# A change to a kernel

A Trainium2 kernel in raw Bass. Each change is traced through the code before it is run; then its result is given, and at the end why.

## The inputs

The reference program's inputs, by name, type and shape:

~~~text
x: float32 [128, 32, 128]
ctx_1024: float32 [128, 257, 128]
fside_BxS2_0: float32 [128, 257]
itok_BxS2_0_99: int32 [128, 257]
mask_1x1xSxS2_fk1: float32 [1, 1, 32, 257]
L0_xattn_Wq: float32 [128, 128]
L0_xattn_bq: float32 [128]
L0_xattn_Wk: float32 [128, 128]
L0_xattn_bk: float32 [128]
L0_xattn_Wv: float32 [128, 128]
L0_xattn_bv: float32 [128]
L0_xattn_Wo: float32 [128, 128]
L0_xattn_bo: float32 [128]
L0_attn_time_decay: float32 [128]
L0_attn_time_first: float32 [128]
L0_attn_key_w: float32 [128, 128]
L0_attn_value_w: float32 [128, 128]
L0_attn_recep_w: float32 [128, 128]
L0_attn_out_w: float32 [128, 128]
L0_ffn_gate_w: float32 [128, 24]
L0_ffn_gate_b: float32 [24]
L0_ffn_w1: float32 [24, 128, 512]
L0_ffn_b1: float32 [24, 512]
L0_ffn_w2: float32 [24, 512, 128]
L0_ffn_b2: float32 [24, 128]
L1_xattn_wq_w: float32 [128, 128]
L1_xattn_wq_b: float32 [128]
L1_xattn_wk_w: float32 [128, 128]
L1_xattn_wk_b: float32 [128]
L1_xattn_wv_w: float32 [128, 128]
L1_xattn_wv_b: float32 [128]
L1_xattn_dense_w: float32 [128, 128]
L1_xattn_dense_b: float32 [128]
L1_attn_Wq: float32 [128, 512]
L1_attn_Wkv: float32 [128, 1024]
L1_attn_Wo: float32 [512, 128]
L1_attn_bo: float32 [128]
L1_attn_rel_emb: float32 [32, 8]
L1_ffn_W_exp: float32 [128, 512]
L1_ffn_b_exp: float32 [512]
L1_ffn_up_weights: float32 [9, 256, 2, 2]
L1_ffn_up_bias: float32 [512]
L1_ffn_down_weights: float32 [9, 256, 2, 2]
L1_ffn_W_con: float32 [512, 128]
L1_ffn_b_con: float32 [128]
L1_ffn_down_bias: float32 [128]
L2_xattn_wq: float32 [128, 128]
L2_xattn_bq: float32 [128]
L2_xattn_wk: float32 [128, 128]
L2_xattn_bk: float32 [128]
L2_xattn_wv: float32 [128, 128]
L2_xattn_bv: float32 [128]
L2_xattn_wo: float32 [128, 128]
L2_xattn_bo: float32 [128]
L2_attn_segment_pos: int32 [8, 512]
L2_attn_a_param: float32 [128]
L2_attn_ig_w: float32 [8, 16, 16]
L2_attn_ig_b: float32 [8, 16]
L2_attn_ag_w: float32 [8, 16, 16]
L2_attn_ag_b: float32 [8, 16]
L2_ffn_Wr: float32 [128, 8]
L2_ffn_W1: float32 [8, 128, 512]
L2_ffn_b1: float32 [8, 512]
L2_ffn_W2: float32 [8, 512, 128]
L2_ffn_b2: float32 [8, 128]
L2_ffn_fw1: float32 [128, 512]
L2_ffn_fb1: float32 [512]
L2_ffn_fw2: float32 [512, 128]
L2_ffn_fb2: float32 [128]
L3_xattn_Wq: float32 [128, 128]
L3_xattn_Wk: float32 [128, 128]
L3_xattn_Wv: float32 [128, 128]
L3_xattn_Wo: float32 [128, 128]
L3_xattn_bo: float32 [128]
L3_attn_in_proj_w: float32 [384, 128]
L3_attn_in_proj_b: float32 [384]
L3_attn_out_proj_w: float32 [128, 128]
L3_attn_out_proj_b: float32 [128]
L3_ffn_gate_w: float32 [8, 128]
L3_ffn_expert_w1: float32 [8, 128, 256]
L3_ffn_expert_w2: float32 [8, 256, 128]
L3_ffn_ln_gamma: float32 [128]
L3_ffn_ln_beta: float32 [128]
~~~

## The kernel

This version passes the check below. Parts that the changes do not touch are left out, as marked.

~~~python
from contextlib import ExitStack
import concourse.bass as bass
from concourse import mybir
F32 = mybir.dt.float32
I32 = mybir.dt.int32
ACT = mybir.ActivationFunctionType
ALU = mybir.AluOpType
AX = mybir.AxisListType
P = 128
NB = 128
S = 32
KEYS = 257
# ... lines 13 to 16 left out
GROUPS = TILES // GT
# ... lines 18 to 44 left out
SIGNALS = ["dve_passed", "pe_passed", "act_passed", "dve_step", "act_step", "pool_step",
           "var_ready", "rstd_ready", "stat_ready", "xn_ready", "xd_ready", "xnT_psum", "xnT_ready",
           "proj_psum0", "proj_psum1", "proj_psum2", "proj_done0", "proj_done1", "proj_done2",
           "q_built", "v_turned", "v_built", "scores", "centred", "exp_ready", "sums_ready", "probs_ready", "pT_ready",
           "av_psum", "heads_ready", "y_psum", "x_added",
           "kv_psum", "k_psum", "k_ready", "v_ready", "s_summed", "exp_done", "pT_psum", "a_ready",
           "o_ready", "pb_ready", "pl_psum", "pl_ready", "pT2_psum", "pT2_ready",
# ... lines 52 to 55 left out
        self.sem, self.base, self.unit = sem, base, unit
# ... lines 57 to 100 left out
def program(nc, T, out):
    with ExitStack() as ctx:
# ... lines 103 to 105 left out
        B = [ctx.enter_context(nc.psum_tensor(f"bank{i}", [P, 512], F32)) for i in range(8)]
        X = sb("X", [P, TILES, P])
# ... lines 108 to 136 left out
        with ExitStack() as c1, nc.Block() as block:
# ... lines 138 to 142 left out
            def _(sp):
                sp.dma_start(V[:], T["vecs"]).then_inc(vecs_loaded.sem, 16)
                for dst, src in ((X, xt), (C, T["consts"])):
# ... lines 146 to 165 left out
            def _(dve):
# ... lines 167 to 193 left out
                st_.link(dve.tensor_copy(decay[:, :, 1:S], ex[:, 2, 0:S - 1].unsqueeze(1).to_broadcast([P, 16, S - 1])))
# ... lines 195 to 201 left out
        def norm(add_back=False, XN=None, fetch=None, jobs=(), gates=()):
            with ExitStack() as c2:
# ... lines 204 to 234 left out
                def _(dve):
                    st_ = Steps(dve, sig, "dve_step")
                    st_.count(dve.memset(nhalf[:], -0.5))
                    for h in range(2):
                        hs = slice(h * HT, (h + 1) * HT)
                        for t in range(h * HT, (h + 1) * HT):
                            st_.count(dve.bn_stats(st[:, t:t + 1, :], X[:, t:t + 1, :]))
# ... lines 242 to 256 left out
                    for k in range(GROUPS):
                        if NA + k < GROUPS:
                            for j in range(GT):
                                t = (NA + k) * GT + j
                                ins = dve.tensor_scalar(xn[:, t, :], X[:, t, :], mean[:, t:t + 1], rstd[:, t:t + 1],
# ... lines 262 to 271 left out
                    if add_back:
                        for g in range(GROUPS):
                            wait_normed(dve, g)
                            xg = X[:, g * GT:(g + 1) * GT, :]
# ... lines 276 to 278 left out
                def _(act):
                    for k in range(GROUPS + 3):
                        if k < NA:
                            act.wait_ge(*stat_ready(1 if k < GROUPS // 2 else 2))
                            for t in range(k * GT, (k + 1) * GT):
                                ins = act.activation(xn[:, t, :], X[:, t, :], ACT.Identity, bias=nmr[:, t:t + 1], scale=rstd[:, t:t + 1])
# ... lines 285 to 313 left out
        def project(jobs):
            psum = [sig(f"proj_psum{j}", 8) for j in range(len(jobs))]
            done = [sig(f"proj_done{j}", 8) for j in range(len(jobs))]
            with nc.Block() as block:
                @block.tensor
                def _(pe):
                    with pe.Fori(0, GROUPS // 2) as i:
                        for q in range(2):
                            g = i * 2 + q
                            for j, (dst, wt, src, bias, scale) in enumerate(jobs):
                                pe.wait_ge(*done[j](g - 1))
                                pe.matmul(B[2 * j + q][:], wt, src[:, bass.ds(g * GW, GW)],
                                          start=True, stop=True).then_inc(psum[j].sem, 1)
                @block.vector
                def _(dve):
                    with dve.Fori(0, GROUPS // 2) as i:
                        for q in range(2):
                            g = i * 2 + q
                            for j in (0, 2):
                                if j < len(jobs):
                                    dst, wt, src, bias, scale = jobs[j]
                                    dve.wait_ge(*psum[j](g + 1))
                                    dve.tensor_scalar(dst[:, bass.ds(g * GW, GW)], B[2 * j + q][:], bias, scale,
                                                      ALU.add, ALU.mult).then_inc(done[j].sem, 1)
                if len(jobs) > 1:
                    assert jobs[1][4] == 1.0
                    @block.scalar
                    def _(act):
                        with act.Fori(0, GROUPS // 2) as i:
                            for q in range(2):
                                g = i * 2 + q
                                act.wait_ge(*psum[1](g + 1))
                                act.activation(jobs[1][0][:, bass.ds(g * GW, GW)], B[2 + q][:], ACT.Identity,
                                               bias=jobs[1][3]).then_inc(done[1].sem, 1)
        def attn16(name, src, bv, bo, causal):
            with ExitStack() as c2:
# ... lines 350 to 368 left out
                pT_ready, av_psum = sig("pT_ready", 32), sig("av_psum", 32)
                heads_ready, y_psum, x_added = sig("heads_ready", 32), sig("y_psum", 32), sig("x_added", 32)
# ... lines 371 to 373 left out
                N = TILES
                def masked(eng, dst, srcap, mask):
                    return eng.tensor_tensor(dst, srcap.unsqueeze(2).to_broadcast([P, BPT, 4, S]),
                                             mask.unsqueeze(1).unsqueeze(3).to_broadcast([P, BPT, 4, S]), ALU.mult)
# ... lines 378 to 382 left out
                def _(pool):
                    def stages(t, q, ok):
                        pool.wait_ge(*scores(t - 1))
                        tok = bass.ds(t * P, P)
# ... lines 387 to 395 left out
                def _(pe):
                    def stages(t, q, ok):
# ... lines 398 to 411 left out
                        if ok(u):
                            pe.wait_ge(*pT_ready(u + 1))
# ... lines 414 to 421 left out
                        if ok(u):
                            pe.wait_ge(*heads_ready(u + 1))
                            pe.wait_ge(*x_added(u - 1))
# ... lines 425 to 428 left out
                            ins.then_inc(y_psum.sem, 1)
                    run(pe, stages, 2)
                @block.scalar
                def _(act):
                    def stages(t, q, ok):
# ... lines 434 to 437 left out
                        if ok(u):
# ... lines 439 to 441 left out
                            act.wait_ge(*y_psum(u - 1))
# ... lines 443 to 448 left out
                def _(dve):
# ... lines 450 to 456 left out
                    def turn(t, q):
                        dve.wait_ge(*v_built(t - 1))
                        dve.transpose(vt[:, q, :], VT[:, bass.ds(t * P, P)]).then_inc(v_turned.sem, 1)
                    def stages(t, q, ok):
                        if ok(t):
# ... lines 462 to 465 left out
                            st_.link(dve.tensor_reduce(mx[:, q, :], sv, AX.X, ALU.max))
                            dve.tensor_tensor(sv, sv, mx[:, q, :].unsqueeze(2).to_broadcast([P, 16, S]),
                                              ALU.subtract).then_inc(centred.sem, 1)
                        u, z = t - 3, 1 - q
                        if ok(u):
                            dve.wait_ge(*y_psum(u + 1))
                            xt_ = X[:, bass.ds(u, 1), :]
                            dve.tensor_tensor(xt_, xt_, B[4 + z][:, 0:P].unsqueeze(1), ALU.add).then_inc(x_added.sem, 1)
                        if ok(t + 1):
                            turn(t + 1, 1 - q)
                        if ok(t):
                            dve.wait_ge(*exp_ready(t + 1))
                            sv = SB[t % 4][:].rearrange("p (g k) -> p g k", k=S)
                            st_.link(dve.tensor_reduce(sm[:, q, :], sv, AX.X, ALU.add))
                            st_.link(dve.reciprocal(sm[:, q, :], sm[:, q, :]))
                            dve.tensor_tensor(e[:, q, :].rearrange("p (g k) -> p g k", k=S), sv,
                                              sm[:, q, :].unsqueeze(2).to_broadcast([P, 16, S]), ALU.mult).then_inc(e_normed.sem, 1)
                            dve.wait_ge(*e_normed(t + 1))
                            dve.wait_ge(*av_psum(t - 1))
                            dve.transpose(pt[:, q, :], e[:, q, :]).then_inc(pT_ready.sem, 1)
                    run(dve, stages, 3)
                    st_.close()
        def rwkv():
            with ExitStack() as c2:
# ... lines 490 to 497 left out
                y_psum, x_added = sig("y_psum", 8), sig("x_added", 8)
                block = c2.enter_context(nc.Block())
                def per_batch(ap, n):
                    return ap.unsqueeze(1).to_broadcast([P, 16, n])
                @block.vector
                def _(dve):
# ... lines 504 to 506 left out
                    for k in range(GROUPS + 1):
                        g, q = k, k % 2
                        if g < GROUPS:
# ... lines 510 to 514 left out
                            dve.wait_ge(*y_psum(g - 1))
# ... lines 516 to 520 left out
                        if g >= 0:
                            dve.wait_ge(*y_psum(g + 1))
                            xg = X[:, g * GT:(g + 1) * GT, :]
                            dve.tensor_tensor(xg, xg, B[g % 2][:].rearrange("p (t d) -> p t d", t=GT), ALU.add).then_inc(x_added.sem, 1)
                    st_.close()
                @block.tensor
                def _(pe):
                    for g in range(GROUPS):
                        q = g % 2
                        pe.wait_ge(*scan_ready(g + 1))
                        pe.wait_ge(*x_added(g - 1))
# ... lines 532 to 534 left out
                        ins.then_inc(y_psum.sem, 1)
        def rglru():
            with ExitStack() as c2:
# ... lines 538 to 547 left out
                scan_ready, y_psum, x_added = sig("scan_ready", 8), sig("y_psum", 8), sig("x_added", 8)
# ... lines 549 to 556 left out
                def _(act):
# ... lines 558 to 563 left out
                    for g in range(GROUPS):
# ... lines 565 to 567 left out
                        act.wait_ge(*y_psum(g - 1))
# ... lines 569 to 571 left out
                def _(dve):
# ... lines 573 to 581 left out
                    for k in range(GROUPS + 1):
# ... lines 583 to 594 left out
                        if g >= 0:
                            dve.wait_ge(*y_psum(g + 1))
                            xg = X[:, g * GT:(g + 1) * GT, :]
                            dve.tensor_tensor(xg, xg, B[g % 2][:].rearrange("p (t d) -> p t d", t=GT), ALU.add).then_inc(x_added.sem, 1)
                    st_.close()
                @block.tensor
                def _(pe):
                    for g in range(GROUPS):
                        q = g % 2
                        pe.wait_ge(*scan_ready(g + 1))
                        pe.wait_ge(*x_added(g - 1))
                        for j in range(GT):
                            ins = pe.transpose(B[q][:, j * P:(j + 1) * P], p[:, q, j * P:(j + 1) * P], ident)
                        ins.then_inc(y_psum.sem, 1)
        def gate_logits(G, E, gw, bias_row):
            with ExitStack() as c2:
# ... lines 611 to 624 left out
                def _(dve):
                    st_ = Steps(dve, sig, "dve_step")
                    for h in range(2):
# ... lines 628 to 632 left out
                        if bias_row is not None:
                            st_.count(dve.tensor_tensor(g, lg, bias[:].unsqueeze(1).to_broadcast([P, HT_, E]), ALU.add))
# ... lines 635 to 638 left out
        def bc(ap, E):
            return ap.unsqueeze(2).to_broadcast([P, TILES, E])
        def pick(st_, dve, G, m, hot, E, tmp):
            rev = const("rev")[:, 0:E].unsqueeze(1).to_broadcast([P, TILES, E])
            st_.link(dve.tensor_reduce(m[:], G, AX.X, ALU.max))
            st_.link(dve.tensor_tensor(hot, G, bc(m[:], E), ALU.is_equal))
            st_.link(dve.tensor_tensor(hot, hot, rev, ALU.mult))
            st_.link(dve.tensor_reduce(tmp[:], hot, AX.X, ALU.max))
            st_.link(dve.tensor_tensor(hot, hot, bc(tmp[:], E), ALU.is_equal))
        def route(kind, E, gw, bias_row, chosen):
            with ExitStack() as c2:
# ... lines 650 to 676 left out
                def _(dve):
# ... lines 678 to 691 left out
                    else:
                        st_.link(dve.tensor_reduce(m1[:], G[:], AX.X, ALU.max))
                        dve.tensor_tensor(G[:], G[:], bc(m1[:], E), ALU.subtract).then_inc(a_done.sem, 1)
                        dve.wait_ge(*b_done(1))
                        st_.link(dve.tensor_reduce(m1[:], G[:], AX.X, ALU.add))
# ... lines 697 to 704 left out
                    if kind == "capacity":
# ... lines 706 to 738 left out
                        st_.link(dve.tensor_reduce(g2[:], h2[:], AX.X, ALU.add))
                    st_.close()
        def experts(E, FC, Y, Cmb, w1, b1, w2, ready=None):
            with ExitStack() as c2:
# ... lines 743 to 754 left out
                down_psum, x_added = sig("down_psum", steps), sig("x_added", steps)
# ... lines 756 to 769 left out
                def _(sp):
                    def body(e, h, s, last):
                        sp.wait_ge(*down_psum(8 * (e - 1)))
                        sp.dma_start(W1[:, s, :], w1[bass.ds(e, 1)].rearrange("e p f -> p (e f)")).then_inc(w_loaded[s].sem, 16)
                        sp.dma_start(B1[:, s, :], b1[bass.ds(e, 1)].rearrange("e p c -> p (e c)")).then_inc(w_loaded[s].sem, 16)
                        sp.dma_start(W2[:, s], w2[bass.ds(e, 1)].rearrange("e (c p) n -> p (e c) n", p=P)).then_inc(w_loaded[s].sem, 16)
# ... lines 776 to 778 left out
                def _(pe):
                    def up(e, g, q, s):
                        for c in range(FC):
# ... lines 782 to 784 left out
                            pe.matmul(bank[:], W1[:, s, c * P:(c + 1) * P], XNT[:, bass.ds(g * GW, GW)],
                                      start=True, stop=True).then_inc(up_psum.sem, 1)
                    def down(e, g, q, s):
                        n = e * GROUPS + g
                        pe.wait_ge(*gelu_ready((n + 1) * FC))
                        pe.wait_ge(*x_added(n - 1))
# ... lines 791 to 826 left out
                def _(dve):
                    def body(e, h, s, last):
                        def fn(e, g, q):
                            n = e * GROUPS + g
                            dve.wait_ge(*down_psum(n + 1))
                            dve.wait_ge(*x_added(n - 7))
                            for j in range(GT):
                                t = g * GT + j
                                yt = Y[:, bass.ds(t, 1), :]
                                bj = B[4 + q][:, j * P:(j + 1) * P]
                                if Cmb is None:
                                    ins = dve.tensor_tensor(yt, bj.unsqueeze(1), yt, ALU.add)
                                else:
                                    ins = dve.scalar_tensor_tensor(
                                        out=yt, in0=bj.unsqueeze(1), scalar=Cmb[:, bass.ds(t, 1), bass.ds(e, 1)].rearrange("p a b -> p (a b)"),
                                        in1=yt, op0=ALU.mult, op1=ALU.add)
                            ins.then_inc(x_added.sem, 1)
                        over_groups(dve, e, fn)
                    over_experts(dve, body)
        def attn8():
            with ExitStack() as c2:
                def sb2(n, shape):
                    return hold(c2, n, shape)
                BPS, N = BPT, TILES
# ... lines 851 to 884 left out
                scores, centred, exp_ready, pT_ready = (sig(n, N) for n in ("scores", "centred", "exp_ready", "pT_ready"))
                s_summed = sig("s_summed", N)
                av_psum, o_ready, a_ready, y_psum, x_added = (sig(n, N) for n in ("av_psum", "o_ready", "a_ready", "y_psum", "x_added"))
# ... lines 888 to 897 left out
                def _(pe):
                    def stages(t, q, ok):
                        z = 1 - q
                        if ok(t):
                            tok = bass.ds(t * P, P)
# ... lines 903 to 906 left out
                            pe.wait_ge(*x_added(t - 1))
# ... lines 908 to 916 left out
                        if ok(u):
                            pe.wait_ge(*pT_ready(u + 1))
                            pe.wait_ge(*o_ready(u))
                            pe.wait_ge(*a_ready(u))
# ... lines 921 to 941 left out
                        if ok(u):
                            pe.wait_ge(*o_ready(u + 1))
                            pe.wait_ge(*a_ready(u + 1))
# ... lines 945 to 949 left out
                            ins.then_inc(y_psum.sem, 1)
                    run(pe, stages, 1)
                @block.scalar
                def _(act):
                    def stages(t, q, ok):
# ... lines 955 to 962 left out
                        if ok(u):
                            act.wait_ge(*av_psum(u + 1))
                            act.wait_ge(*y_psum(u - 1))
# ... lines 966 to 972 left out
                def _(dve):
                    st_ = Steps(dve, sig, "dve_step")
                    def stages(t, q, ok):
# ... lines 976 to 981 left out
                        if ok(u):
                            dve.wait_ge(*av_psum(u + 1))
                            dve.wait_ge(*y_psum(u - 1))
                            dve.tensor_copy(o[:, z, 2, :], B[6][:, 0:P])
                            dve.tensor_copy(o[:, z, 3, :], B[7][:, 0:P]).then_inc(a_ready.sem, 1)
                        if ok(t):
                            dve.wait_ge(*scores(t + 1))
                            ev = e[:, q].rearrange("p h (b k) -> p h b k", k=S)
                            for h in range(2):
                                ins = dve.tensor_tensor(ev[:, h], B[2 + h][:, 0:P].rearrange("p (b k) -> p b k", k=S),
                                                        bias[:, h, :].unsqueeze(1).to_broadcast([P, BPS, S]), ALU.add)
# ... lines 993 to 998 left out
                            st_.link(dve.tensor_reduce(m, eg, AX.X, ALU.max))
                            dve.tensor_tensor(eg, eg, m.unsqueeze(2).to_broadcast([P, 8, S]), ALU.subtract).then_inc(centred.sem, 1)
                        if ok(u):
                            dve.wait_ge(*y_psum(u + 1))
                            xt_ = X[:, bass.ds(u, 1), :]
                            dve.tensor_tensor(xt_, xt_, B[1][:, 0:P].unsqueeze(1), ALU.add).then_inc(x_added.sem, 1)
                        if ok(t):
                            dve.wait_ge(*exp_ready(t + 1))
                            st_.link(dve.tensor_reduce(m, eg, AX.X, ALU.add))
                            st_.link(dve.reciprocal(m, m))
                            st_.link(dve.tensor_tensor(eg, eg, m.unsqueeze(2).to_broadcast([P, 8, S]), ALU.mult))
                            dve.transpose(pt[:, q].rearrange("p h s -> p (h s)"), e[:, q].rearrange("p h s -> p (h s)"))\
                                .then_inc(pT_ready.sem, 1)
                    run(dve, stages, 1, st_, 10)
                    st_.close()
        def place(E, K, M, token_of, copy_of, expert_of, blocks):
            with ExitStack() as c2:
# ... lines 1016 to 1045 left out
                def _(dve):
# ... lines 1047 to 1064 left out
                    st_.link(dve.tensor_tensor(above[:], cum[:, :, TILES - 1:TILES].to_broadcast([P, E, 32]),
                                                const("multiples").unsqueeze(1).to_broadcast([P, E, 32]), ALU.is_gt))
                    st_.link(dve.tensor_tensor(cum[:], cum[:], tot[:], ALU.subtract))
                    st_.link(dve.tensor_reduce(nb[:], above[:], AX.X, ALU.add))
                    st_.link(dve.tensor_tensor_scan(end[:], const("ones")[:, 0:E], nb[:], 0.0, ALU.mult, ALU.add))
                    st_.link(dve.tensor_tensor(ended[:], end[0:1, :].unsqueeze(1).to_broadcast([1, blocks, E]),
                                                const("block_no")[0:1, 0:blocks].unsqueeze(2).to_broadcast([1, blocks, E]), ALU.is_le))
                    st_.link(dve.tensor_tensor(nb[:], end[:], nb[:], ALU.subtract))
                    st_.link(dve.tensor_reduce(at[:], ended[:], AX.X, ALU.add))
                    st_.link(dve.tensor_scalar(nb[:], nb[:], float(P), -1.0, ALU.mult, ALU.add))
                    st_.link(dve.tensor_scalar(at[:], at[:], float(E - 1), None, ALU.min))
                    st_.link(dve.tensor_tensor(cum[:], cum[:], nb[:].unsqueeze(2).to_broadcast([P, E, TILES]), ALU.add))
# ... lines 1077 to 1082 left out
                    for k in range(K):
                        st_.link(dve.tensor_tensor(A[:], M[k][:], pos[:], ALU.mult))
                        st_.link(dve.tensor_reduce(slot[:, k, :], A[:], AX.X, ALU.add))
                    if K == 2:
                        st_.link(dve.tensor_reduce(has[:], M[1][:], AX.X, ALU.add))
# ... lines 1088 to 1116 left out
        def sparse_experts(E, K, FC, w1, kept, W2, B1, b2s, w2_loaded, g, token_of, copy_of, expert_of, blocks, Y):
            with ExitStack() as c2:
# ... lines 1119 to 1121 left out
                N = blocks
                with ExitStack() as c3:
# ... lines 1124 to 1142 left out
                    def expert(eng, b):
                        return eng.value_load(expert_of[0:1, bass.ds(b, 1)], min_val=0, max_val=E - 1)
                    @block.gpsimd
                    def _(pool):
                        pool.wait_ge(*kept(8))
                        for x in range(N + 4):
                            if x < N:
                                if x >= 4:
                                    pool.wait_ge(*x_turned(x - 3))
                                pool.indirect_dma_start(xb[:, x % 4, :], None, T["token_rows"],
                                                        bass.IndirectOffsetOnAxis(ap=token_of[:, x:x + 1], axis=0))\
                                    .then_inc(gathered[x % 4].sem, 16)
                            b = x - 4
                            if b >= 0:
                                pool.wait_ge(*yb_ready(b + 1))
                                pool.indirect_dma_start(T["copy_outs"], bass.IndirectOffsetOnAxis(ap=copy_of[:, b:b + 1], axis=0),
# ... lines 1159 to 1162 left out
                    def _(sp):
                        expert_at = {}
                        def stages(x, r_, i, ok):
# ... lines 1166 to 1169 left out
                            if ok(x):
                                sp.wait_ge(*u_psum(x - 3))
                                sp.dma_start(W1[:, r_, :], w1[bass.ds(expert_at[r_], 1)].rearrange("e p f -> p (e f)"))\
# ... lines 1173 to 1175 left out
                    def _(pe):
                        pe.wait_ge(*w2_loaded)
                        second_of = {}
                        def stages(x, r_, i, ok):
# ... lines 1180 to 1199 left out
                            if ok(b):
# ... lines 1201 to 1204 left out
                                for c in range(FC):
                                    ins = pe.matmul(B[6 + q][:, 0:P], hT[:, q, c * P:(c + 1) * P],
                                                    W2[:, bass.ds(e, 1), c, :].rearrange("p e n -> p (e n)"),
# ... lines 1208 to 1211 left out
                    def _(act):
                        act.wait_ge(*w2_loaded)
                        def stages(x, r_, i, ok):
                            b, q = x - 1, (r_ - 1) % 2
                            if ok(b):
# ... lines 1217 to 1220 left out
                                for c in range(FC):
                                    ins = act.activation(hT[:, q, c * P:(c + 1) * P], B[2 + q][:, c * P:(c + 1) * P], ACT.Gelu,
                                                         bias=B1[:, bass.ds(e, 1), c])
# ... lines 1224 to 1226 left out
                    def _(dve):
                        dve.wait_ge(*w2_loaded)
                        def stages(x, r_, i, ok):
# ... lines 1230 to 1235 left out
                            if ok(b):
                                e = expert(dve, b) if b2s is not None else None
                                dve.wait_ge(*yb_psum(b + 1))
                                if not isinstance(b, int) or b >= 4:
# ... lines 1240 to 1242 left out
                                else:
                                    dve.sem_inc(sig.sems["dve_passed"], 1)
                                    dve.tensor_tensor(yb[:, j, :], B[6 + q][:, 0:P], b2s[:, bass.ds(e, 1), :].rearrange("p e n -> p (e n)"),
# ... lines 1246 to 1250 left out
                x_added = sig("x_added", GROUPS)
# ... lines 1252 to 1254 left out
                def _(sp):
                    for gr in range(GROUPS):
                        if gr >= RING:
                            sp.wait_ge(*x_added(gr - RING + 1))
# ... lines 1259 to 1261 left out
                def _(dve):
                    st_ = Steps(dve, sig, "dve_step")
                    for gr in range(GROUPS):
                        dve.wait_ge(*back[gr % RING](K * (gr // RING + 1)))
                        for k in range(K):
                            for j in range(GT):
# ... lines 1268 to 1270 left out
                                else:
                                    ins = dve.scalar_tensor_tensor(out=X[:, t, :], in0=yg[:, gr % RING, k, j, :], scalar=g[k][:, t:t + 1],
                                                                   in1=X[:, t, :], op0=ALU.mult, op1=ALU.add)
                                if k == K - 1 and j == GT - 1:
                                    ins.then_inc(x_added.sem, 1)
# ... lines 1276 to 1280 left out
        def moe(kind, E, K, FC, blocks, gw, bias_row, w1, b1, w2, b2, add_back, Y=None):
            with ExitStack() as c0:
# ... lines 1283 to 1291 left out
                def fetch(sp):
# ... lines 1293 to 1296 left out
                    if b2 is not None:
                        sp.dma_start(b2s[:].rearrange("p e n -> p (e n)"),
                                     b2.rearrange("e n -> (e n)").unsqueeze(0).to_broadcast([P, E * P])).then_inc(w2_loaded.sem, 16)
# ... lines 1300 to 1339 left out
        def xattn(name):
            bias = name != "x3"
            with ExitStack() as c2:
# ... lines 1343 to 1351 left out
                vs = sb2("vs", [P, 8, 2 * P])
# ... lines 1353 to 1361 left out
                N = NB
# ... lines 1363 to 1367 left out
                pT_psum, pT_ready, pT2_psum, pT2_ready = (sig(n, N) for n in ("pT_psum", "pT_ready", "pT2_psum", "pT2_ready"))
                pb_ready = sig("pb_ready", N)
                pl_psum, pl_ready = sig("pl_psum", TILES), sig("pl_ready", TILES)
                av_psum, a_ready, o_ready = (sig(n, N) for n in ("av_psum", "a_ready", "o_ready"))
                y_psum, x_added = sig("y_psum", TILES), sig("x_added", TILES)
                row_loaded = sig("row_loaded", 4 if name == "x1" else 0)
                last_loaded, last_psum, last_ready = sig("w_loaded", 1), sig("a_done", 1), sig("b_done", 1)
                DEPTH = 7
                U = 8
                block = c2.enter_context(nc.Block())
                def run(eng, stages, steps=None, per=0):
                    for x in range(U):
                        stages(x, x, 0, lambda b: 0 <= b < N)
                    with (steps.loop(1, N // U, per) if steps else eng.Fori(1, N // U)) as i:
                        for r_ in range(U):
                            stages(i * U + r_, r_, i, lambda b: True)
                    for x in range(N, N + DEPTH):
                        stages(x, x % U, x // U, lambda b: 0 <= b < N)
                @block.sync
                def _(sp):
                    sp.dma_start(clast[:], T["ctx_last"]).then_inc(last_loaded.sem, 16)
                    if name == "x1":
                        for A in range(4):
                            sp.dma_start(maskq[32 * A:32 * A + 32, :], T["mask"]).then_inc(row_loaded.sem, 16)
                    def load(x, b, j):
                        sp.wait_ge(*kv_psum(b - 3))
                        sp.dma_start(ct[j][:], T["ctxT"].rearrange("p (b k) -> p b k", k=KEYS)[:, bass.ds(b, 1), :]
                                     .rearrange("p b k -> p (b k)")).then_inc(loads[j].sem, 16)
                        if rows is not None:
                            sp.wait_ge(*s_summed(4 * (b - 3)))
                            sp.dma_start(rows[j][:], T["rows_" + name][bass.ds(b, 1), :].to_broadcast([P, KEYS]))\
                                .then_inc(loads[j].sem, 16)
                        if keep is not None:
                            sp.wait_ge(*k_ready(b - 3))
                            sp.dma_start(keep[j][:], T["rows_keep"][bass.ds(b, 1), :].to_broadcast([P, KEYS]))\
                                .then_inc(loads[j].sem, 16)
                    for x in range(8):
                        load(x, x, x % 4)
                    with sp.Fori(1, N // U) as i:
                        for r_ in range(U):
                            load(0, i * U + r_, r_ % 4)
                @block.gpsimd
                def _(pool):
                    def stages(x, r_, i, ok):
                        b, q = x, r_ % 2
                        if ok(b):
                            pool.wait_ge(*scores(4 * (b - 1)))
                            pool.tensor_tensor(qb[:, q], QT[:, bass.ds(b * S, S)].unsqueeze(1).to_broadcast([P, 4, S]),
                                               const("head").unsqueeze(2).to_broadcast([P, 4, S]), ALU.mult)\
                                .then_inc(q_built.sem, 1)
                        b, j, tq = x - 3, (r_ - 3) % 4, (r_ - 3) % 8 // 4
                        if ok(b):
                            pool.wait_ge(*p_ready(b + 1))
                            if j == 0:
                                pool.wait_ge(*pl_psum((b // 4 if isinstance(b, int) else i * (U // 4) + (r_ - 3) // 4) - 1))
                            pool.tensor_tensor(PB[:, tq, :, j, :], sx[:, j, :, KEYS - 1:KEYS].to_broadcast([P, 4, S]),
                                               const("eye32").unsqueeze(1).to_broadcast([P, 4, S]), ALU.mult)\
                                .then_inc(pb_ready.sem, 1)
                        b, j = x - 2, (r_ - 2) % 4
                        if ok(b):
                            pool.wait_ge(*rs_ready(b + 1))
                            pool.tensor_tensor(sx[:, j, :, 0:KEYS], sx[:, j, :, 0:KEYS], rs[:, j, :].unsqueeze(2).to_broadcast([P, 4, KEYS]),
                                               ALU.mult).then_inc(p_ready.sem, 1)
                    run(pool, stages)
                @block.tensor
                def _(pe):
                    pe.wait_ge(*last_loaded(1))
                    pe.matmul(B[7][:, 0:NB], w(name + "_v"), clast[:], start=True, stop=True)
                    pe.matmul(B[7][:, P:2 * P], ones_row, r(name + "_bo"), start=True, stop=True).then_inc(last_psum.sem, 1)
                    pe.wait_ge(*last_ready(1))
                    def stages(x, r_, i, ok):
                        b, q, j = x - 4, r_ % 2, (r_ - 4) % 4
# ... lines 1440 to 1449 stand in the diff
                                ins = pe.transpose(B[7][:, h * P:(h + 1) * P], sx[:, j, h, P:2 * P], ident)
                            ins.then_inc(pT2_psum.sem, 1)
                        b, j = x, r_ % 4
                        if ok(b):
                            pe.wait_ge(*loads[j](per_load * (i * (U // 4) + r_ // 4 + 1)))
                            pe.wait_ge(*k_ready(b))
                            pe.matmul(B[4][:, 0:KEYS], w(name + "_k"), ct[j][:], start=True, stop=True).then_inc(k_psum.sem, 1)
                            pe.wait_ge(*v_ready(b))
                            for c in range(2):
                                ins = pe.matmul(B[5][:, c * P:(c + 1) * P], ct[j][:, c * P:(c + 1) * P], w(name + "_v"),
                                                start=True, stop=True)
                            ins.then_inc(kv_psum.sem, 1)
                        b, q, j = x - 4, r_ % 2, (r_ - 4) % 4
                        if ok(b):
                            pe.wait_ge(*pT2_ready(b + 1))
                        if r_ % 4 == 2 and ok(x - 10):
                            pe.wait_ge(*pl_ready((x - 10) // 4 + 1 if isinstance(x, int) else i * (U // 4) + (r_ - 10) // 4 + 1))
                            if not ok(b):
                                pe.wait_ge(*pT2_ready(N))
                            pe.matmul(B[7][:, P:2 * P], oT[:], w(name + "_o"), start=True, stop=True).then_inc(y_psum.sem, 1)
                        if r_ % 4 == 1 and ok(x - 9):
                            tl, tq = (x - 9) // 4 if isinstance(x, int) else i * (U // 4) + (r_ - 9) // 4, (r_ - 9) % 8 // 4
                            pe.wait_ge(*pb_ready(4 * (tl + 1)))
                            if not ok(b):
                                pe.wait_ge(*pT2_ready(N))
                                pe.wait_ge(*x_added(tl))
                            for g in range(4):
                                ins = pe.matmul(B[7][32 * g:32 * g + 32, 0:P], const("of_head"), PB[:, tq, g].rearrange("p b s -> p (b s)"),
                                                start=True, stop=True, tile_position=(0, 32 * g), skip_group_check=True)
# ... lines 1479 to 1490 stand in the diff
                        b, q = x - 1, (r_ - 1) % 2
                        if ok(b):
                            pe.wait_ge(*k_ready(b + 1))
                            pe.wait_ge(*q_built(b + 1))
                            pe.wait_ge(*s_summed(4 * b))
                            for h in range(4):
                                p = slice(32 * h, 32 * h + 32)
                                pe.matmul(B[h][:, 0:KEYS], qb[p, q].rearrange("p j s -> p (j s)"), kT[p, q, :],
                                          start=True, stop=True, tile_position=(32 * h, 0)).then_inc(scores.sem, 1)
                    run(pe, stages)
                @block.scalar
                def _(act):
                    def stages(x, r_, i, ok):
                        def exps(b, hs, j):
                            for h in hs:
                                act.wait_ge(*s_summed(4 * b + h + 1))
                                ins = act.activation(sx[:, j, h, 0:KEYS], sx[:, j, h, 0:KEYS], ACT.Exp, bias=nm[:, j, h:h + 1], scale=-1.0,
                                                     accum_out=sm[:, j, h:h + 1])
                            return ins
                        if ok(x - 2):
                            exps(x - 2, (0,), (r_ - 2) % 4)
                        b, q = x - 4, r_ % 2
                        if ok(b):
                            act.wait_ge(*pT2_psum(b + 1))
                            act.wait_ge(*av_psum(b - 1))
                            act.copy(pt[:, q, 1, :], B[7][:]).then_inc(pT2_ready.sem, 1)
                        if ok(x - 2):
                            exps(x - 2, (1, 2, 3), (r_ - 2) % 4).then_inc(exp_done.sem, 1)
                        b, q = x, r_ % 2
                        if ok(b):
                            if keep is None:
                                act.wait_ge(*k_psum(b + 1))
                                act.wait_ge(*scores(4 * (b - 1)))
                                act.activation(kT[:, q, :], B[4][:, 0:KEYS], ACT.Identity, bias=v(name + "_bk")).then_inc(k_ready.sem, 1)
                            else:
                                act.wait_ge(*kv_psum(b + 1))
                                act.wait_ge(*av_psum(b - 7))
                                act.copy(vs[:, r_, :], B[5][:, 0:2 * P]).then_inc(v_ready.sem, 1)
                    run(act, stages)
                @block.vector
                def _(dve):
                    st_ = Steps(dve, sig, "dve_step")
                    dve.wait_ge(*last_psum(1))
                    st_.count(dve.tensor_copy(VL[:], B[7][:, 0:NB]))
                    st_.link(dve.tensor_copy(bor[:], B[7][:, P:2 * P]))
                    st_.link(dve.tensor_tensor(X[:], X[:], bor[:].unsqueeze(1).to_broadcast([P, TILES, P]), ALU.add))
                    dve.sem_inc(last_ready.sem, 1)
                    if name == "x1":
                        dve.wait_ge(*row_loaded(4))
                        st_.link(dve.tensor_scalar(maskq[:], maskq[:], -1.0e9, None, ALU.mult))
                    def stages(x, r_, i, ok):
                        def reduce(b, j, hs):
                            add = maskq[:] if rows is None else rows[j][:]
                            for h in hs:
                                dve.wait_ge(*scores(4 * b + h + 1))
                                dve.sem_inc(sig.sems["dve_passed"], 1)
                                dve.tensor_tensor_reduce(sx[:, j, h, 0:KEYS], B[h][:, 0:KEYS], add, -1.0, 3.0e38, ALU.add, ALU.min,
                                                         nm[:, j, h:h + 1]).then_inc(s_summed.sem, 1)
                        b, j = x - 3, (r_ - 3) % 4
                        if ok(b):
                            dve.wait_ge(*exp_done(b + 1))
                            dve.wait_ge(*p_ready(b - 3))
                            dve.reciprocal(rs[:, j, :], sm[:, j, :]).then_inc(rs_ready.sem, 1)
                        b, j = x - 2, (r_ - 2) % 4
                        if ok(b):
                            dve.wait_ge(*pT2_psum(b - 3))
                            dve.wait_ge(*pb_ready(b - 3))
                            reduce(b, j, (0, 1))
                        b, q = x - 4, r_ % 2
                        if ok(b):
                            dve.wait_ge(*pT_psum(b + 1))
                            dve.wait_ge(*av_psum(b - 1))
                            dve.tensor_copy(pt[:, q, 0, :], B[6][:]).then_inc(pT_ready.sem, 1)
                        if ok(x - 2):
                            reduce(x - 2, (r_ - 2) % 4, (2, 3))
                        b, q, j = x, r_ % 2, r_ % 4
                        if ok(b):
                            if keep is not None:
                                dve.wait_ge(*k_psum(b + 1))
                                dve.wait_ge(*scores(4 * (b - 1)))
                                dve.tensor_tensor(kT[:, q, :], B[4][:, 0:KEYS], keep[j][:], ALU.mult).then_inc(k_ready.sem, 1)
                            else:
# ... lines 1573 to 1586 stand in the diff
                        b, q = x - 5, (r_ - 5) % 2
# ... lines 1588 to 1597 stand in the diff
                            dve.wait_ge(*o_ready(4 * (tl + 1)))
                            for k in range(4):
                                to = oT[:, k * S:(k + 1) * S]
                                ins = dve.scalar_tensor_tensor(out=to, in0=B[7][:, k * S:(k + 1) * S], scalar=VL[:, bass.ds(tl * 4 + k, 1)],
                                                               in1=to, op0=ALU.mult, op1=ALU.add)
                            ins.then_inc(pl_ready.sem, 1)
                    run(dve, stages)
                    st_.close()
        def butterfly_ffn():
            H2 = 512
            with ExitStack() as c2:
                def sb2(n, shape):
                    return hold(c2, n, shape)
                W1, W2, B1 = sb2("W1", [P, 1, H2]), sb2("W2", [P, 1, 4, P]), sb2("B1", [P, 1, 4])
                with ExitStack() as c3:
                    wu, wd = (hold(c3, n, [P, 9, 2 * H2]) for n in ("wu", "wd"))
                    wb = hold(c3, "wb", [32, 9, 2 * S])
                    U, D = hold(c3, "U", [P, H2]), hold(c3, "D", [P, H2])
                    ub, ubt = hold(c3, "ub", [32, 2, S]), hold(c3, "ubt", [P, 4])
                    ready_early, row_loaded = sig("w_loaded0", 4), sig("w_loaded1", 2)
                    def fetch(sp):
                        sp.dma_start(wb[:], T["up_wb"]).then_inc(row_loaded.sem, 16)
                        sp.dma_start(ub[:, 0, :], T["b_exp"]).then_inc(row_loaded.sem, 16)
                        sp.dma_start(wu[:], T["up_w"].rearrange("s n -> (s n)").unsqueeze(0).to_broadcast([P, 9 * 2 * H2])
                                     .rearrange("p (s n) -> p s n", s=9)).then_inc(ready_early.sem, 16)
                        sp.dma_start(wd[:], T["down_w"].rearrange("s n -> (s n)").unsqueeze(0).to_broadcast([P, 9 * 2 * H2])
                                     .rearrange("p (s n) -> p s n", s=9)).then_inc(ready_early.sem, 16)
                        sp.dma_start(U[:], T["W_exp"]).then_inc(ready_early.sem, 16)
                        sp.dma_start(D[:], T["W_conT"]).then_inc(ready_early.sem, 16)
                    norm(fetch=fetch)
                    tu, td_ = (hold(c3, n, [P, 2 * H2]) for n in ("tu", "td"))
                    tb = hold(c3, "tb", [32, 2 * S])
                    both = hold(c3, "both", [P, P])
                    spread = sig("w_loaded", 4)
                    b_done, c_done, d_done = (sig(n, 1) for n in ("b_done", "c_done", "d_done"))
                    block = c3.enter_context(nc.Block())
                    @block.sync
                    def _(sp):
                        sp.wait_ge(*b_done(1))
                        for k in range(4):
                            sp.dma_start(ubt[k * S:(k + 1) * S, :], ub[:, 0, 4 * k:4 * k + 4]).then_inc(spread.sem, 16)
                    def product(dve, out, vec, wt, o):
                        half = wt.free_size() // 2
                        return dve.tensor_tensor(out[:, o * half:(o + 1) * half], vec, wt[:, o * half:(o + 1) * half], ALU.mult)
                    def pair_sum(dve, vec, prod, st):
                        pr = prod.rearrange("p (o n i t) -> p n o i t", o=2, i=2, t=st)
                        return dve.tensor_tensor(vec.rearrange("p (n o t) -> p n o t", o=2, t=st),
                                                 pr[:, :, :, 0, :], pr[:, :, :, 1, :], ALU.add)
                    @block.vector
                    def _(dve):
                        st_ = Steps(dve, sig, "dve_step")
                        dve.wait_ge(*row_loaded(2))
                        st_.link(dve.memset(ub[:, 1, :], 0.0))
                        for s in range(5):
                            for o in range(2):
                                st_.count(product(dve, tb[0:16, :], ub[0:16, 0, :], wb[0:16, s, :], o))
                            st_.wait()
                            st_.link(pair_sum(dve, ub[0:16, 0, :], tb[0:16, :], 1 << s))
                        st_.link(dve.transpose(ub[:, 1, :], ub[:, 0, :]))
                        for s in range(5, 9):
                            st = 1 << (s - 5)
                            for o in range(2):
                                st_.count(product(dve, tb[:, 0:S], ub[:, 1, 0:16], wb[:, s, 0:S], o))
                            st_.wait()
                            ins = pair_sum(dve, ub[:, 1, 0:16], tb[:, 0:S], st)
# ... lines 1663 to 1666 left out
                        for s in range(9):
                            up_st, down_st = 1 << s, 1 << (8 - s)
                            for o in range(2):
                                st_.count(product(dve, tu[:], U[:], wu[:, s, :], o))
                                st_.count(product(dve, td_[:], D[:], wd[:, 8 - s, :], o))
                            st_.wait()
                            st_.count(pair_sum(dve, U[:], tu[:], up_st))
# ... lines 1674 to 1676 left out
                        st_.count(dve.tensor_copy(W1[:, 0, :], U[:]))
# ... lines 1678 to 1682 left out
                        st_.link(dve.tensor_tensor(X[:], X[:], both[:].unsqueeze(1).to_broadcast([P, TILES, P]), ALU.add))
# ... lines 1684 to 1692 left out
                experts(1, 4, X, None, None, None, None, ready=(W1, W2, B1))
        def norm_affine_add(Y):
            with ExitStack() as c2:
# ... lines 1696 to 1701 left out
                x_added, stored = sig("x_added", 8), sig("stored", 8)
# ... lines 1703 to 1715 left out
                def _(dve):
                    st_ = Steps(dve, sig, "dve_step")
                    with st_.loop(0, GROUPS, GT) as g:
                        for j in range(GT):
                            st_.count(dve.bn_stats(st[:, bass.ds(g * GT + j, 1), :], Y[:, bass.ds(g * GT + j, 1), :]))
# ... lines 1721 to 1732 left out
                    with st_.loop(0, GROUPS // 2, 12) as i:
                        for q in range(2):
                            g = i * 2 + q
                            for j in range(GT):
                                t = g * GT + j
                                st_.count(dve.tensor_scalar(yn[:, q, j, :], Y[:, bass.ds(t, 1), :], mean[:, bass.ds(t, 1)],
                                                            rstd[:, bass.ds(t, 1)], ALU.subtract, ALU.mult))
                            st_.wait()
                            st_.link(dve.tensor_tensor(yn[:, q], yn[:, q], gb[:, 0, :].unsqueeze(1).to_broadcast([P, GT, P]), ALU.mult))
                            st_.link(dve.tensor_tensor(yn[:, q], yn[:, q], gb[:, 1, :].unsqueeze(1).to_broadcast([P, GT, P]), ALU.add))
                            xg = X[:, bass.ds(g * GT, GT), :]
                            dve.tensor_tensor(xg, xg, yn[:, q], ALU.add).then_inc(x_added.sem, 1)
                    st_.close()
                @block.sync
                def _(sp):
                    with sp.Fori(0, GROUPS) as g:
                        sp.wait_ge(*x_added(g + 1))
                        sp.dma_start(ot[:, bass.ds(g * GT, GT), :], X[:, bass.ds(g * GT, GT), :]).then_inc(stored.sem, 16)
# ... lines 1751 to 1776 left out
def layout(inputs):
# ... lines 1778 to 1809 left out
    vs = {"x0_bq": a["L0_xattn_bq"], "x0_bk": a["L0_xattn_bk"], "x0_bv": a["L0_xattn_bv"],
# ... lines 1811 to 1816 left out
    for c in range(4):
        vs[f"up_b{c}"] = a["L1_ffn_up_bias"][c * P:(c + 1) * P]
    out["vecs"] = np.ascontiguousarray(np.stack([vs[n] for n in VECS], axis=1))
# ... lines 1820 to 1890 left out
~~~

## The check

Each version is built for the chip and then run in the instruction-level simulator with its race detector on. The run must end, and the outputs must be finite and agree with the reference within bounds. A version can fail by a data race, a semaphore race, a deadlock, NaN or inf, wrong values, a read of memory that it has not written, or a refusal by the build. The simulator fills memory that was never written with NaN and refuses most reads of bytes that still belong to an earlier tile. The race detector takes semaphore waits and drains, with what follows from them, as order. Queue order serves between TensorE's matmuls and transposes, except in the row-tile case below; on another engine it does not order a compute instruction's write after an earlier compute instruction's read, whatever the distance. It also counts as data races, when nothing orders them, two engines on one PSUM bank and 32-partition quadrant, reads included; two matmuls from different row tiles of one tiling mode into one bank and quadrant; and two Pool instructions in which different Q7 cores both read or both write the same 16 partitions, the cores being counted from each operand's start partition. A wait on an engine's compute instruction covers its earlier compute instructions. Most reads of SBUF or PSUM bytes last written under another tensor's name are refused, padding included.

## Change 1, to the kernel above

~~~diff
--- before.py
+++ after.py
@@ -1440,10 +1440,10 @@
                         if ok(b):
                             pe.wait_ge(*p_ready(b + 1))
                             pe.wait_ge(*pT_ready(b))
-                            pe.wait_ge(*a_ready(b - 1))
                             for h in range(4):
                                 ins = pe.transpose(B[6][:, h * P:(h + 1) * P], sx[:, j, h, 0:P], ident)
                             ins.then_inc(pT_psum.sem, 1)
+                            pe.wait_ge(*a_ready(b - 1))
                             pe.wait_ge(*pl_ready((x - 6) // 4 if isinstance(x, int) else i * (U // 4) + (r_ - 6) // 4))
                             pe.wait_ge(*x_added((x - 7) // 4 if isinstance(x, int) else i * (U // 4) + (r_ - 7) // 4))
                             for h in range(4):
@@ -1479,12 +1479,12 @@
                             ins.then_inc(pl_psum.sem, 1)
                         b, q, j8 = x - 5, (r_ - 5) % 2, (r_ - 5) % 8
                         if ok(b):
-                            pe.wait_ge(*pT_ready(b + 2 if not isinstance(b, int) else min(b + 2, N)))
-                            pe.wait_ge(*pT2_ready(b + 1))
+                            pe.wait_ge(*pT_ready(b + 1))
+                            pe.wait_ge(*pT2_ready(b + 2 if not isinstance(b, int) else min(b + 2, N)))
                             pe.wait_ge(*a_ready(b))
                             for c in range(2):
                                 for h in range(4):
-                                    ins = pe.matmul(B[6][32 * h:32 * h + 32, 0:P], vs[:, j8, c * P + 32 * h:c * P + 32 * h + 32],
+                                    ins = pe.matmul(B[7][32 * h:32 * h + 32, 2 * P:3 * P], vs[:, j8, c * P + 32 * h:c * P + 32 * h + 32],
                                                     pt[:, q, c, h * P:(h + 1) * P], start=(c == 0), stop=(c == 1),
                                                     tile_position=(0, 32 * h), skip_group_check=True)
                             ins.then_inc(av_psum.sem, 1)
@@ -1573,14 +1573,11 @@
                                 dve.wait_ge(*kv_psum(b + 1))
                                 dve.wait_ge(*av_psum(b - 7))
                                 dve.tensor_copy(vs[:, r_, :], B[5][:, 0:2 * P]).then_inc(v_ready.sem, 1)
-                        if r_ % 4 == 2 and ok(x - 10):
-                            t = (x - 10) // 4 if isinstance(x, int) else i * (U // 4) + (r_ - 10) // 4
-                            dve.wait_ge(*y_psum(t + 1))
-                            xt_ = X[:, bass.ds(t, 1), :]
-                            dve.tensor_tensor(xt_, xt_, B[7][:, P:2 * P].unsqueeze(1), ALU.add).then_inc(x_added.sem, 1)
                         b, q = x - 6, (r_ - 6) % 2
                         if ok(b):
                             dve.wait_ge(*a_ready(b + 1))
+                            if (r_ - 6) % 4 == 0:
+                                dve.wait_ge(*y_psum(b // 4 if isinstance(b, int) else i * (U // 4) + (r_ - 6) // 4))
                             dve.tensor_reduce(oT[:, ((r_ - 6) % 4) * S:((r_ - 6) % 4) * S + S],
                                               a[:, q].rearrange("p (j s) -> p s j", j=4), AX.X, ALU.add)\
                                 .then_inc(o_ready.sem, 1)
@@ -1588,10 +1585,15 @@
                         if ok(b):
                             dve.wait_ge(*av_psum(b + 1))
                             dve.scalar_tensor_tensor(out=a[:, q].rearrange("p (j s) -> p j s", j=4),
-                                                     in0=B[6][:, 0:P].rearrange("p (j s) -> p j s", j=4),
+                                                     in0=B[7][:, 2 * P:3 * P].rearrange("p (j s) -> p j s", j=4),
                                                      scalar=v(name + "_bv" if bias else "zero"),
                                                      in1=const("head").unsqueeze(2).to_broadcast([P, 4, S]),
                                                      op0=ALU.add, op1=ALU.mult).then_inc(a_ready.sem, 1)
+                        if r_ % 4 == 2 and ok(x - 10):
+                            t = (x - 10) // 4 if isinstance(x, int) else i * (U // 4) + (r_ - 10) // 4
+                            dve.wait_ge(*y_psum(t + 1))
+                            xt_ = X[:, bass.ds(t, 1), :]
+                            dve.tensor_tensor(xt_, xt_, B[7][:, P:2 * P].unsqueeze(1), ALU.add).then_inc(x_added.sem, 1)
                         if r_ % 4 == 1 and ok(x - 9):
                             tl = (x - 9) // 4 if isinstance(x, int) else i * (U // 4) + (r_ - 9) // 4
                             dve.wait_ge(*pl_psum(tl + 1))
~~~

### Trace

1. Hunks in order.
 - PE, b = x-4: `a_ready(b - 1)` moves from before the B[6] transposes to before the B[7] ones.
 - PE, b = x-5: the AV output moves from B[6][0:P] to B[7][2P:3P]. Its waits become `pT_ready(b + 1)` and `pT2_ready(min(b + 2, N))`.
 - DVE: the residual add (reads B[7][P:2P], increments x_added) leaves its old place. The oT reduce gains a `y_psum(b // 4)` wait once per four batches.
 - DVE: the `a` build reads B[7][2P:3P], and the residual add now follows it.

2. B[6] after the move. Its writers are the transposes of batch x-4, and its reader is the DVE copy `pt[:, q, 0, :]`, which increments pT_ready. PE waits `pT_ready(b)` before the next transposes, so dropping a_ready there costs nothing.

3. The new oT wait. At x=10, b=4 and the wait is y_psum(1). PE issues y for t=0 at x=10, before AV. Could this cycle? Before that y, PE needs a_ready(5), pl_ready(1) and x_added(0), all from DVE stages up to 9. It also needs pT2_ready(7), where ACT needs av_psum(6-1), from PE stage 9, and the s_summed of head 0 for batch 8. That sum and the pT copy come earlier in DVE's stage 10 than the reduce. In the loop with r_=2, b=8i-4 and the argument is 2i-1, equal to b//4. No cycle. The wait also holds the oT overwrite until the y matmul has read it, which the residual add's earlier position used to do.

4. B[7] on a middle trip, x=17 (r_=1). PE waits a_ready(12) before the transposes of batch 13, covering DVE's read of AV batch 11. It then waits `pT2_ready(b + 1)` = 14, which covers ACT's whole-bank copy. Next come the pl matmuls for tl=2 into 0:P, then AV of batch 12 into 2P:3P. DVE waits av_psum(13), builds `a`, then waits pl_psum(3) and reads 0:P. PE has no B[7] write after AV in this stage.

5. Next trip, x=18 (r_=2). The B[7] transposes wait a_ready(13), pl_ready(3) and x_added(2), so both DVE reads of stage 17 are closed. Then y for t=2 goes to P:2P and AV of batch 13 to 2P:3P. DVE takes `a` after av_psum(14), then adds y. At x=19 the transposes wait x_added((19-7)//4)=3, which is that add. The residual add's new place keeps it from overlapping the AV write.

6. Written-bits in B[7]. AV's c=0 uses start=True on each quadrant and clears the bank's bits there, not the data. The pl and y groups are single complete matmuls, so no open sum is lost; the Trainium skill's PSUM page states this rule. AV's c=1 follows c=0 in the same quadrant with other starts only in other quadrants. All AV tiles have row position 0, so no row tiles mix. DVE's `scalar_tensor_tensor` has one PSUM tensor input, which is legal.

7. The drain, where `ok(x-4)` is false from x=132. Steps 4 and 5 rest on `a_ready(b - 1)` inside that guarded block. What takes its place?
 - x=131: transposes of batch 127, with a_ready(126); then AV of batch 126.
 - x=132 (r_=4): b=127 for AV. It waits pT_ready(128), pT2_ready(128) and a_ready(127), writes B[7][2P:3P], and sets av_psum to 128. DVE then reads that slice for batch 127 and only afterwards raises a_ready to 128.
 - x=133 (r_=5, so r_%4==1, ok(124)): tl=31. PE waits `pb_ready(4 * (tl + 1))` = 128, `pT2_ready(N)` = 128 and `x_added(tl)` = 31, then writes B[7] 0:P on all four quadrants.

8. Does any of those imply a_ready(128)? pb_ready(128) comes from Pool at its x=130 and rests on p_ready. pT2_ready(128) is ACT's copy at x=131. x_added(31) is the residual add of t=30, which DVE issues at x=130, before its `a` build of batch 127. PE issues nothing else between AV 127 and pl 31: projections, transposes and scores are all past N. The AV's own `a_ready(b)` is 127, one short. So the pl matmul writes bank 7 while DVE's read of bank 7, same quadrants, is unordered with it. Columns differ, but the check counts by bank and quadrant.

9. Last trip, x=134: y waits pl_ready(32). DVE reaches that only after o_ready(128), hence after a_ready(128), so this one is ordered and the drain can end.

10. Weighing. No cycle, lost partial sum or unwritten read appears. The missing order at x=133 does not depend on layout, and occurs in each xattn call. Expected failure: a PSUM bank conflict between PE's final pl matmuls and DVE's final AV read.

Verdict before the run: it fails with a data race (chance of passing: 5 in 100).

### Result

The version failed with a data race.

~~~text
PsumBankConflict: PSUM bank conflict (core 0): DVE READ(bank7) and the earlier PE WRITE(bank7) both use PSUM bank 7, partitions 0-31, and nothing orders them: the earlier instruction is PE instruction #4642 and engine DVE is only synchronized with PE instructions through #4641.
Prior Instruction I-7803 :  PE Matmult wait:S[x_added]>=95 out=[dt.float32@bank7_set:[[512, 32], [1, 128]]] in=[dt.float32@PB_1_set+512:[[1024, 128], [1, 128]], dt.float32@C_set+480:[[704, 128], [1, 32]]] start_tensor_calc=True stop_tensor_calc=True tile_size=(128, 32) tile_position=(0, 0) 
Current Instruction I-8903 : DVE TensorScalarPtr wait:S[av_psum]>=176 out=[dt.float32@a_1_set+128:[[256, 128], [1, 128]]] in=[dt.float32@bank7_set+256:[[512, 128], [1, 128]], dt.float32@V_set+5:[[22, 128], [1, 1]], dt.float32@C_set+132:[[704, 128], [1, 4], [0, 32]]] op0=AluOpType.add reverse0=False op1=AluOpType.mult reverse1=False apply_transpose=False is_tensor_scalar_addr=False is_scalar_tensor_tensor=True is_tensor_tensor_scan=False negate_second_output=False  update:S[a_ready]++1
~~~

## Trying a fix

Step 8 found this fault. PE #4642, waiting for x_added>=95, is the first pl matmul at x=133; the DVE read waiting for av_psum>=176 is the `a` build of batch 127 in a_1. PE must wait for a_ready(128) before that matmul.

~~~diff
--- before.py
+++ after.py
@@ -1474,4 +1474,5 @@
                                 pe.wait_ge(*pT2_ready(N))
                                 pe.wait_ge(*x_added(tl))
+                                pe.wait_ge(*a_ready(N))
                             for g in range(4):
                                 ins = pe.matmul(B[7][32 * g:32 * g + 32, 0:P], const("of_head"), PB[:, tq, g].rearrange("p b s -> p (b s)"),
~~~

The wait puts DVE's last AV read before the final pl matmuls in every xattn call; on earlier trips the transposes' wait already does so. A deadlock is the new risk, but DVE raises a_ready to 128 in its stage 132, needing only AV of batch 127, which PE issued before. The y matmul is ordered through pl_ready(32). A hidden second fault remains possible, though the other reordered waits retrace cleanly. Chance of passing: 92 in 100.

The patched version passed the check.

The pass confirms that `pe.wait_ge(*a_ready(N))` orders DVE's last AV read before the final pl matmuls and that the drain still ends; the patched version was not run on a chip. The patch cures the fault and keeps the whole change. It gives up PE's freedom to start those pl matmuls before that read, once per xattn call. The moved lines passed together, so no hunk is proven alone.

## Why change 1 failed

The check counts accesses of two engines to one PSUM bank and 32-partition quadrant as a data race when nothing orders them, whatever the columns. Before change 1, AV sat in bank 6, so this read could not meet a bank 7 write. The Trainium skill's PSUM page gives the same rule for silicon: overlapping accesses raise PSUM_COLLISION and readers mostly get wrong data, so a chip is exposed too (not run).

The trace in hindsight. The forecast was right. Steps 7 and 8 decided it: the wait on `a_ready(b - 1)` vanishes with its guard, and none of PE's waits at x=133 takes its place. The patched version's pass agrees with steps 3 and 9, which found no cycle and an ordered last y matmul, and with steps 4 and 5 on the middle trips. No second fault showed. No deciding step rested on left-out lines.

To carry over. When a matmul result moves to another PSUM bank, check each other writer of that bank against its reader in the drain too, where a wait that orders them on ordinary trips may sit inside a guard that is now false.
